# Reordering the last expert pass: its 32 remaining rows use a free PSUM bank and are scaled and stored ahead of the 128 main rows

A Trainium2 kernel in raw Bass, reviewed for correctness before it was run.

## The reference

~~~python
import numpy as np
import jax
import jax.numpy as jnp
def _softmax(x, axis=-1):
    return jax.nn.softmax(x, axis=axis)
def _gelu(x):
    return jax.nn.gelu(x, approximate=True)
def _silu(x):
    return jax.nn.silu(x)
def _sigmoid(x):
    return jax.nn.sigmoid(x)
def _layernorm(x, axis=-1, eps=1e-05):
    m = jnp.mean(x, axis=axis, keepdims=True)
    v = jnp.var(x, axis=axis, keepdims=True)
    return (x - m) / jnp.sqrt(v + eps)
def _scatter_add(tgt, idx, src, axis=0):
    return tgt.at[idx].add(src)
def _segment_sum(src, seg, n):
    return jax.ops.segment_sum(src, seg, n)
kernel_name = 'mk_decoder_postln_d1_seqx_r4_727fcc'
def setup_inputs(seed: int=0):
    np.random.seed(seed)
    _w = jnp.asarray
    def _rec_inputs():
        import jax
        import jax.numpy as jnp
        _rk = jax.random.key(seed)
        x = -0.0002928 + 1 * jax.random.normal(jax.random.fold_in(_rk, 1), (8, 256, 256), jnp.float32)
        _lenS = 256 - jax.random.randint(jax.random.fold_in(_rk, 7), (8,), 0, max(1, 256 // 4) + 1, jnp.int32)
        _lenS2 = 256 - jax.random.randint(jax.random.fold_in(_rk, 8), (8,), 0, max(1, 256 // 4) + 1, jnp.int32)
        _ctx_1024P = jax.random.normal(jax.random.fold_in(_rk, 11), (8, 16, 256), jnp.float32)
        _ctx_1024c = jax.random.dirichlet(jax.random.fold_in(_rk, 511), 0.3 * jnp.ones((16,), jnp.float32), (8, 256))
        _ctx_1024t = jnp.einsum('bsk,bkd->bsd', _ctx_1024c, _ctx_1024P)
        _ctx_1024t = _ctx_1024t * jax.lax.rsqrt(jnp.mean(jnp.square(_ctx_1024t)) + 1e-12) * 0.953939
        ctx_1024 = -1.39393e-06 + 0.999914 * (_ctx_1024t + 0.3 * jax.random.normal(jax.random.fold_in(_rk, 611), (8, 256, 256), jnp.float32))
        return (x, ctx_1024)
    x, ctx_1024 = _rec_inputs()
    def _L0_attn_setup():
        import jax, jax.numpy as jnp
        import numpy as np
        B, T, D = (2, 512, 256)
        H, W = (16, 64)
        HD = D // H
        key = jax.random.key(seed)
        ks = jax.random.split(key, 5)
        s = 0.02
        return {'x': jax.random.normal(ks[0], (B, T, D), dtype=jnp.float32), 'Wqkv': jax.random.normal(ks[1], (3 * D, D), dtype=jnp.float32) * s, 'bqkv': jax.random.normal(ks[2], (3 * D,), dtype=jnp.float32) * s, 'Wo': jax.random.normal(ks[3], (D, D), dtype=jnp.float32) * s, 'bo': jax.random.normal(ks[4], (D,), dtype=jnp.float32) * s}
    _L0_attn_all = _L0_attn_setup()
    _L0_attn_in = {k: v for k, v in _L0_attn_all.items() if k in ('Wqkv', 'bqkv', 'Wo', 'bo')}
    del _L0_attn_all
    def _L0_xattn_setup():
        import jax, jax.numpy as jnp
        import numpy as np
        NUM_HEADS = 16
        EMBED = 256
        ATTN = 256
        HEAD_DIM = ATTN // NUM_HEADS
        NEG = -2.0 ** 32 + 1.0
        LN_EPS = 1e-05
        def _layer_norm(x, gamma, beta):
            mu = jnp.mean(x, axis=-1, keepdims=True)
            var = jnp.mean(jnp.square(x - mu), axis=-1, keepdims=True)
            return (x - mu) * jax.lax.rsqrt(var + LN_EPS) * gamma + beta
        key = jax.random.key(seed)
        ks = jax.random.split(key, 12)
        B, S = (2, 512)
        scale_in = 1.0 / np.sqrt(EMBED)
        return {'query': jax.random.normal(ks[0], (B, S, EMBED), jnp.float32), 'key': jax.random.normal(ks[1], (B, S, EMBED), jnp.float32), 'value': jax.random.normal(ks[2], (B, S, EMBED), jnp.float32), 'Wq': jax.random.normal(ks[3], (EMBED, ATTN), jnp.float32) * scale_in, 'bq': jnp.zeros((ATTN,), jnp.float32), 'Wk': jax.random.normal(ks[4], (EMBED, ATTN), jnp.float32) * scale_in, 'bk': jnp.zeros((ATTN,), jnp.float32), 'Wv': jax.random.normal(ks[5], (EMBED, ATTN), jnp.float32) * scale_in, 'bv': jnp.zeros((ATTN,), jnp.float32), 'gamma': jnp.ones((ATTN,), jnp.float32), 'beta': jnp.zeros((ATTN,), jnp.float32)}
    _L0_xattn_all = _L0_xattn_setup()
    _L0_xattn_in = {k: v for k, v in _L0_xattn_all.items() if k in ('Wq', 'bq', 'Wk', 'bk', 'Wv', 'bv', 'gamma', 'beta')}
    del _L0_xattn_all
    def _L0_ffn_setup():
        import jax, jax.numpy as jnp
        import numpy as np
        NUM_GROUPS = 2
        EXPERT_CAPACITY = 160
        NUM_SELECTED = 2
        key = jax.random.key(seed)
        k1, k2, k3, k4 = jax.random.split(key, 4)
        B, S, H, E, F = (4, 512, 256, 8, 1024)
        return {'input_emb': jax.random.normal(k1, (B, S, H), dtype=jnp.float32), 'w_router': jax.random.normal(k2, (H, E), dtype=jnp.float32) * 0.02, 'wi': jax.random.normal(k3, (E, H, F), dtype=jnp.float32) * 0.02, 'wo': jax.random.normal(k4, (E, F, H), dtype=jnp.float32) * 0.02}
    _L0_ffn_all = _L0_ffn_setup()
    _L0_ffn_in = {k: v for k, v in _L0_ffn_all.items() if k in ('w_router', 'wi', 'wo')}
    del _L0_ffn_all
    return {'x': x, 'ctx_1024': ctx_1024, 'L0_attn_Wqkv': _L0_attn_in['Wqkv'], 'L0_attn_bqkv': _L0_attn_in['bqkv'], 'L0_attn_Wo': _L0_attn_in['Wo'], 'L0_attn_bo': _L0_attn_in['bo'], 'L0_xattn_Wq': _L0_xattn_in['Wq'], 'L0_xattn_bq': _L0_xattn_in['bq'], 'L0_xattn_Wk': _L0_xattn_in['Wk'], 'L0_xattn_bk': _L0_xattn_in['bk'], 'L0_xattn_Wv': _L0_xattn_in['Wv'], 'L0_xattn_bv': _L0_xattn_in['bv'], 'L0_xattn_gamma': _L0_xattn_in['gamma'], 'L0_xattn_beta': _L0_xattn_in['beta'], 'L0_ffn_w_router': _L0_ffn_in['w_router'], 'L0_ffn_wi': _L0_ffn_in['wi'], 'L0_ffn_wo': _L0_ffn_in['wo']}
def reference(x, ctx_1024, L0_attn_Wqkv, L0_attn_bqkv, L0_attn_Wo, L0_attn_bo, L0_xattn_Wq, L0_xattn_bq, L0_xattn_Wk, L0_xattn_bk, L0_xattn_Wv, L0_xattn_bv, L0_xattn_gamma, L0_xattn_beta, L0_ffn_w_router, L0_ffn_wi, L0_ffn_wo):
    import jax
    import jax.numpy as jnp
    def _L0_attn_ref(x, Wqkv, bqkv, Wo, bo):
        import jax, jax.numpy as jnp
        import numpy as np
        B, T, D = (2, 512, 256)
        H, W = (16, 64)
        HD = D // H
        b, t, d = x.shape
        qkv = x @ Wqkv.T + bqkv
        qkv = qkv.reshape(b, t, 3, H, HD)
        q = jnp.transpose(qkv[:, :, 0], (0, 2, 1, 3))
        k = jnp.transpose(qkv[:, :, 1], (0, 2, 1, 3))
        v = jnp.transpose(qkv[:, :, 2], (0, 2, 1, 3))
        scores = jnp.einsum('bhid,bhjd->bhij', q, k) / jnp.sqrt(jnp.float32(HD))
        i = jnp.arange(t)[:, None]
        j = jnp.arange(t)[None, :]
        mask = (j <= i) & (j >= i - (W - 1))
        scores = jnp.where(mask, scores, -jnp.inf)
        probs = jax.nn.softmax(scores, axis=-1)
        y = jnp.einsum('bhij,bhjd->bhid', probs, v)
        y = jnp.transpose(y, (0, 2, 1, 3)).reshape(b, t, d)
        return y @ Wo.T + bo
    def _L0_xattn_ref(query, key, value, Wq, bq, Wk, bk, Wv, bv, gamma, beta):
        import jax, jax.numpy as jnp
        import numpy as np
        NUM_HEADS = 16
        EMBED = 256
        ATTN = 256
        HEAD_DIM = ATTN // NUM_HEADS
        NEG = -2.0 ** 32 + 1.0
        LN_EPS = 1e-05
        def _layer_norm(x, gamma, beta):
            mu = jnp.mean(x, axis=-1, keepdims=True)
            var = jnp.mean(jnp.square(x - mu), axis=-1, keepdims=True)
            return (x - mu) * jax.lax.rsqrt(var + LN_EPS) * gamma + beta
        B, S, _ = query.shape
        H, D = (NUM_HEADS, HEAD_DIM)
        q = jax.nn.relu(query @ Wq + bq)
        k = jax.nn.relu(key @ Wk + bk)
        v = jax.nn.relu(value @ Wv + bv)
        qh = q.reshape(B, S, H, D)
        kh = k.reshape(B, S, H, D)
        vh = v.reshape(B, S, H, D)
        scores = jnp.einsum('bqhd,bkhd->bhqk', qh, kh) / jnp.sqrt(jnp.float32(D))
        causal = jnp.tril(jnp.ones((S, S), jnp.bool_))
        scores = jnp.where(causal[None, None], scores, jnp.float32(NEG))
        probs = jax.nn.softmax(scores, axis=-1)
        out = jnp.einsum('bhqk,bkhd->bqhd', probs, vh).reshape(B, S, H * D)
        out = out + q
        return _layer_norm(out, gamma, beta)
    def _L0_ffn_ref(input_emb, w_router, wi, wo):
        import jax, jax.numpy as jnp
        import numpy as np
        NUM_GROUPS = 2
        EXPERT_CAPACITY = 160
        NUM_SELECTED = 2
        B, S, H = input_emb.shape
        E = w_router.shape[1]
        G = NUM_GROUPS
        T = B * S // G
        C = EXPERT_CAPACITY
        K = NUM_SELECTED
        x = input_emb.reshape(G, T, H)
        router_logits = jnp.einsum('gth,he->gte', x.astype(jnp.float32), w_router.astype(jnp.float32))
        router_probs = jax.nn.softmax(router_logits, axis=-1)
        gate, idx = jax.lax.top_k(router_probs, K)
        mask = jax.nn.one_hot(idx, E, dtype=jnp.float32)
        mask_kt = jnp.swapaxes(mask, 1, 2).reshape(G, K * T, E)
        pos = jnp.cumsum(mask_kt, axis=1) * mask_kt - 1.0
        pos = jnp.swapaxes(pos.reshape(G, K, T, E), 1, 2)
        disp_k = jax.nn.one_hot(pos, C, dtype=jnp.float32) * mask[..., None]
        dispatch = disp_k.sum(axis=2)
        combine = jnp.einsum('gtk,gtkec->gtec', gate, disp_k)
        expert_in = jnp.einsum('gtec,gth->egch', dispatch, x)
        h = jax.nn.relu(jnp.einsum('egch,ehf->egcf', expert_in, wi))
        expert_out = jnp.einsum('egcf,efh->egch', h, wo)
        y = jnp.einsum('gtec,egch->gth', combine, expert_out)
        return y.reshape(B, S, H)
    x = _layernorm(x + _L0_attn_ref(x, L0_attn_Wqkv, L0_attn_bqkv, L0_attn_Wo, L0_attn_bo), axis=-1)
    x = _layernorm(x + _L0_xattn_ref(x, ctx_1024, ctx_1024, L0_xattn_Wq, L0_xattn_bq, L0_xattn_Wk, L0_xattn_bk, L0_xattn_Wv, L0_xattn_bv, L0_xattn_gamma, L0_xattn_beta), axis=-1)
    x = _layernorm(x + _L0_ffn_ref(x, L0_ffn_w_router, L0_ffn_wi, L0_ffn_wo), axis=-1)
    return x
_drawn_inputs = setup_inputs
def setup_inputs(seed=0):
    import zlib
    import numpy as np
    out = dict(_drawn_inputs(seed))
    spreads = {'L0_xattn_bq': (0.0, 0.1),
     'L0_xattn_bk': (0.0, 2.0),
     'L0_xattn_bv': (0.0, 0.1),
     'L0_xattn_gamma': (1.0, 0.2),
     'L0_xattn_beta': (0.0, 0.1)}
    factors = {'L0_attn_bqkv': 5.039}
    for name, (base, spread) in spreads.items():
        noise = np.random.default_rng([zlib.crc32(name.encode()), seed]).standard_normal(out[name].shape)
        drawn = base * np.exp(spread * noise) if base else spread * noise
        out[name] = jnp.asarray(drawn.astype(out[name].dtype))
    for name, factor in factors.items():
        out[name] = (out[name] * factor).astype(out[name].dtype)
    return out
~~~

## The kernel before

This version passed the check below.

Parts that the change does not touch are left out, as marked.

~~~python
from contextlib import ExitStack
import concourse.bass as bass
from concourse import mybir
F32 = mybir.dt.float32
BF16 = mybir.dt.bfloat16
U32 = mybir.dt.uint32
ALU = mybir.AluOpType
ACT = mybir.ActivationFunctionType
AX = mybir.AxisListType.X
P = 128
B, T, D = 8, 256, 256
H, HD, WIN = 16, 16, 64
C = D // P
HC = H // C
QT = T // P
NT = B * QT
G = H // 4
Q_SLOTS = (0, 1, 0, 1, 2, 0)
K_SLOTS = (0, 0, 1, 1, 0, 2)
SIDE = len(Q_SLOTS) * 16
KR = 6 * HD
MR = 3
KEYS0 = {"s": 192, "c": 256}
JOBS = 3 * G
E, TOPK, CAP, F = 8, 2, 160, 1024
GROUPS = 2
GB = B // GROUPS
GT = NT // GROUPS
FC = F // P
REST = CAP - P
ZW = 2 * D // 8
NG = E * TOPK * GT
ROW = D + 4
SQUARE = 32
ROW_BLOCKS = CAP // SQUARE
D_GROUPS = P // SQUARE
XE_LOADS = D_GROUPS + 2
TOKENS = NT * P
NO_TOKEN = 1e9
ID, GATE, ID4 = D, D + 1, D + 2
BAD = 4096.0
NEG = -3.0e38
EPS = 1e-5
UNITS = [("s", 0), ("s", 1), ("s", 2), ("s", 3), ("c", 0), ("s", 4), ("c", 1), ("s", 5), ("c", 2), ("s", 6), ("c", 3), ("s", 7),
         ("c", 4), ("c", 5), ("c", 6), ("c", 7)]
UNIT_OF = {u: k for k, u in enumerate(UNITS)}
PAIRS = 4
TOK = 3
X1S = 4
WSLOTS = 4
XES = 5
X_SLOT = (0, 1, 2, 3, 0, 1, 2, 0)
X_TURN = (1, 1, 1, 1, 2, 2, 2, 3)
X_BEFORE = {4: 0, 5: 1, 6: 2, 7: 4}
LOADS = ((-20, "x1"), (-19.9, "x2"), (-19.8, "wv"), (-19.7, "rows"), (-3, "one_s"), (-2, "one_c"), (11.52, "x3"), (11.58, "wo"),
         (24.7, "ck"), (24.75, "c0"), (24.8, "cq"), (38.3, "c1"), (38.4, "cv"), (50.1, "wr"))
CLEARS = (4, 5, 6, 7)
SOONER = {0: 5.1, 1: 3.4, 2: 2}
ROWS_BY_ACT = 12
CLOSING = {
# ... lines 61 to 63 left out
PASSES = [(e, 0) for e in range(E)] + [(e, 1) for e in reversed(range(E))]
# ... lines 65 to 148 left out
PLAN = in_order()
WORK_SEGS = ("QS", "KS", "VS", "KC", "XC", "QC", "VC", "FQ", "XR", "RT", "MT", "YA", "YB", "Y2", "WO", "GP", "H0", "H1", "H2", "EY")
WB = 3
WORK_TURN = {seg[0:2]: (i % WB, i // WB) for i, seg in enumerate(seg for seg in PLAN if seg[0] in WORK_SEGS)}
# ... lines 153 to 157 left out
def attention_and_experts(nc: bass.Bass, a, out):
    with ExitStack() as ctx:
        def sb(name, shape, dt=F32):
            return ctx.enter_context(nc.sbuf_tensor(name, shape, dt))
        def sem(name):
            return ctx.enter_context(nc.semaphore(name))
        def sems(name, n):
            return [sem(f"{name}{i}") for i in range(n)]
        work = [ctx.enter_context(nc.psum_tensor(f"work{i}", [P, 512], F32)) for i in range(WB)]
        nat = [ctx.enter_context(nc.psum_tensor(f"nat{i}", [P, 512], F32)) for i in range(2)]
        byk = [ctx.enter_context(nc.psum_tensor(f"byk{i}", [P, 512], F32)) for i in range(2)]
        pv = ctx.enter_context(nc.psum_tensor("pv", [P, 512], F32))
# ... lines 170 to 198 left out
        PAIR_U = H * T
# ... lines 200 to 250 left out
        for i in range(WSLOTS):
            at = i * PAIR_U
            wi.append(arena[:, at:at + C * F].rearrange("p (c n) -> p c n", c=C))
            wo.append(arena[:, at + C * F:at + PAIR_U].rearrange("p (c n) -> p c n", c=FC))
        hT = [flat(xT, "s c t")[:, 0:FC * CAP].rearrange("p (f t) -> p f t", f=FC), flat(ws, "c n")[:, 0:FC * CAP].rearrange("p (f t) -> p f t", f=FC)]
        staged = [flat(vone["s"], "s t h d")[:, i * 2 * ROW:(i + 1) * 2 * ROW] for i in range(3)]
        staged += [flat(parts["q"], "s n c t").bitcast(F32)[:, i * 2 * ROW:(i + 1) * 2 * ROW] for i in range(2)]
        IN_BLOCKS = ROW_BLOCKS * C * SQUARE
        xe = [tile[:, 0:IN_BLOCKS].rearrange("p (b d) -> p b d", b=ROW_BLOCKS) for tile in staged]
        about = [tile[:, IN_BLOCKS:IN_BLOCKS + 2 * (ROW - D)].rearrange("p (t m) -> p t m", t=2) for tile in staged]
        xeT = [flat(tile, "c t")[:, 0:C * CAP].rearrange("p (c t) -> p c t", c=C) for tile in (woT, yn_T)]
        ye = [r["s"], ynat["s"]]
        old_ctx = flat(cT, "s c t")
        last_stats = old_ctx[:, 0:NT * 6].rearrange("p (t s) -> p t s", s=6)
        last_mv = old_ctx[:, NT * 6:NT * 8].rearrange("p (t s) -> p t s", s=2)
        last_rstd, last_log, last_newton, last_shift = (old_ctx[:, NT * i:NT * (i + 1)] for i in (8, 9, 10, 11))
        x_dram = nc.dram_tensor("expert_x", [E * GROUPS * CAP, ROW], F32).ap()
        y_dram = nc.dram_tensor("token_y", [TOKENS + P + P // 4, D], F32).ap()
        ws_in = sem("ws_in"); bias_in = sem("bias_in"); w_s_v_in = sem("w_s_v_in"); rows_in = sem("rows_in"); w_s_o_in = sem("w_s_o_in")
        wc_in = {n: sem(f"w_c_{n}_in") for n in "qkv"}; wr_in = sem("wr_in"); xres_in = sems("xres_in", B)
        x_in = sems("x_in", TOK + 1); c_in = sems("c_in", TOK)
        cleared = sem("cleared"); zeros_ready = sem("zeros_ready")
        ident_ready = sem("ident_ready"); masks_ready = sem("masks_ready"); pool_consts = sem("pool_consts"); ones_in = sems("ones_in", PAIRS)
        v_ones = sem("v_ones"); eps_ready = sem("eps_ready")
        work_full = sems("work_full", WB); work_free = sems("work_free", WB)
        nat_full = sems("nat_full", 2); nat_free = sems("nat_free", 2)
        byk_full = sems("byk_full", 2); exp_ready = sem("exp_ready")
        pv_full = sem("pv_full"); yT_ready = sem("yT_ready")
        part0 = {side: sem(f"part0_{side}") for side in "qk"}
        split = {side: sem(f"split_{side}") for side in "qk"}
        stacked = {side: sems(f"stacked_{side}", PAIRS) for side in "qk"}
        v_sum = sem("v_sum"); v_ready = sem("v_ready")
        mp_ready = sem("mp_ready"); m_rows = sems("m_rows", 2)
        xb_ready = sem("xb_ready"); ynat_ready = sem("ynat_ready")
        x1_ready = sem("x1_ready"); x1b_ready = sem("x1b_ready"); x2_ready = sem("x2_ready")
        var_ready = {n: sem(f"var_ready_{n}") for n in ("s", "c", "out")}
        lnv_ready = {n: sem(f"lnv_ready_{n}") for n in ("s", "c", "out")}
        rstd_ready = {n: sem(f"rstd_ready_{n}") for n in ("s", "c", "out")}
        dve_seq = sem("dve_seq"); pool_seq = sem("pool_seq")
        routed = sem("routed"); gates_ready = sem("gates_ready"); diff_ready = sem("diff_ready"); expd_ready = sem("expd_ready")
        choice_ready = sem("choice_ready"); ids_ready = sem("ids_ready")
        x2_stored = sem("x2_stored"); numbered = sem("numbered"); pool_cols = sem("pool_cols"); shift_ready = sem("shift_ready"); targets = sem("targets"); first_rows = sem("first_rows"); last_scaled = sem("last_scaled")
        put_done = [sems(f"put_done{k}_", 2) for k in range(TOPK)]
        wi_in = sems("wi_in", WSLOTS); wo_in = sems("wo_in", WSLOTS); xe_in = sems("xe_in", XES); xt_ready = sem("xt_ready")
        y_stored = sems("y_stored", 2); got_in = sems("got_in", GB)
        out_ready = sem("out_ready"); out_stored = sem("out_stored")
        def wait(eng, semaphore, value):
            if value > 0:
                eng.wait_ge(semaphore, value)
        def computed(eng, name, k):
            b, n = WORK_TURN[name, k]
            eng.wait_ge(work_full[b], n + 1)
            return work[b]
        def emptied(eng, name, k):
            b, n = WORK_TURN[name, k]
            eng.wait_ge(work_free[b], n + 1)
        def released(name, k):
            return work_free[WORK_TURN[name, k][0]]
        def last_t(eng, k):
            eng.wait_ge(byk_full[(JOBS - 1) % 2], (JOBS * k + JOBS - 1) // 2 + 1)
        def rows_of_maxima(k):
            return mT[0:MR * H, k % 2, :]
        def walk(handlers):
            for name, k, n in PLAN:
                f = handlers.get(name)
                if f is not None:
                    layer, b = UNITS[k]
                    f(k, n, layer, b)
        def x_T(b):
            return xT[:, X_SLOT[b], :, :] if X_SLOT[b] < TOK else cT[:, TOK - 1, :, :]
        block = ctx.enter_context(nc.Block())
        @block.sync
        def _(sp):
# ... lines 324 to 344 left out
            def side_k(k, n, layer, b):
                stack_side("k", k)
                if k < PAIRS:
                    if k == 0:
                        sp.wait_ge(pool_cols, 1)
                    sp.dma_start(stack["k", k][KR:KR + MR, :, :].rearrange("p h t -> p (h t)").rearrange("p (a b) -> p a b", b=P),
                                 onesb[0:MR, :].unsqueeze(1).broadcast_to([MR, H * T // P, P])).then_inc(ones_in[k], 16)
# ... lines 352 to 356 left out
            def EL(x, _, layer, b):
# ... lines 358 to 368 left out
                if x >= XES:
                    sp.wait_ge(xt_ready, x - XES + 1)
                    sp.wait_ge(y_stored[(x - XES) % 2], 32 * ((x - XES) // 2 + 1))
                by_block = x_dram[row:row + CAP, :].rearrange("(b r) d -> r b d", r=SQUARE)
                for g in range(D_GROUPS):
# ... lines 374 to 379 left out
            def XS(k, n, layer, b):
                sp.wait_ge(x2_ready, b + 1)
                sp.dma_start(y_v[:, b * QT:(b + 1) * QT, :], xres[:, b * QT:(b + 1) * QT, 0:D]).then_inc(x2_stored, 16)
            def FL(n, c, layer, _):
                b = n * GB + c
                if c == 0:
                    for i in range(2):
                        sp.wait_ge(y_stored[i], 32 * (E // 2) * (n + 1))
                sp.dma_start(xres[:, b * QT:(b + 1) * QT, 0:D], y_v[:, b * QT:(b + 1) * QT, :]).then_inc(got_in[c], 16)
            def FS(n, c, layer, _):
                b = n * GB + c
                sp.wait_ge(out_ready, b + 1)
                if b == B - 1:
                    sp.wait_ge(last_scaled, 1)
                sp.dma_start(out_v[:, b * QT:(b + 1) * QT, :], xres[:, b * QT:(b + 1) * QT, 0:D]).then_inc(out_stored, 16)
            walk({"LX": LX, "LC": LC, "SQ": side_q, "SC": side_q, "SK": side_k, "CK": side_k, "MT": MT, "EL": EL, "XS": XS, "FL": FL, "FS": FS})
            sp.wait_ge(out_stored, 16 * B)
        @block.tensor
        def _(pe):
            def work_job(name, k, emit):
                b, n = WORK_TURN[name, k]
                wait(pe, work_free[b], n)
                emit(work[b]).then_inc(work_full[b], 1)
            def transposes(bank, srcs):
                for i, src in enumerate(srcs):
# ... lines 405 to 455 left out
            def N(k, j, layer, b):
# ... lines 457 to 462 left out
                job = JOBS * k + j
                wait(pe, nat_free[job % 2], job // 2)
                g, i = divmod(j, 3)
                bank = nat[job % 2]
# ... lines 467 to 474 left out
            def MT(k, n, layer, b):
                pe.wait_ge(mp_ready, k + 1)
                def emit(bank):
                    o = bank[:, :].bitcast(BF16)
                    for t in range(QT):
# ... lines 480 to 499 left out
            def PV(k, g, layer, b):
                pe.wait_ge(exp_ready, JOBS * k + 3 * g + 3)
                if g == 0:
                    if layer == "s":
# ... lines 504 to 537 left out
            def RT(k, n, layer, b):
                if b == 0:
                    pe.wait_ge(wr_in, 16)
                emptied(pe, "XR", k)
                def emit(bank):
                    for t in range(QT):
                        for c in range(C):
                            last = nc.tensor.matmul(bank[:, t * 8:(t + 1) * 8], x2_T[:, c, t * P:(t + 1) * P], wr[:, c, :],
                                                    start=(c == 0), stop=(c == C - 1))
                    return last
                work_job("RT", k, emit)
            def GP(n, _, layer, b):
                pe.wait_ge(pool_consts, 1)
                pe.wait_ge(choice_ready, n + 1)
                def emit(bank):
                    nc.tensor.matmul(bank[:, 0:NG], tri[:, :], choice[:, n, :], start=True, stop=True)
                    return nc.tensor.matmul(bank[:, NG:2 * NG], onesb[:, :], choice[:, n, :], start=False, stop=True, skip_group_check=True)
                work_job("GP", n, emit)
            def hidden(name, features):
                def handle(x, _, layer, b):
                    e, n = PASSES[x]
                    if name == "H0":
                        pe.wait_ge(wi_in[e % WSLOTS], 16 * weight_turn(e, n))
                        pe.wait_ge(xt_ready, x + 1)
                    def emit(bank):
                        for i, f in enumerate(features):
                            for c in range(C):
                                mm = nc.tensor.matmul(bank[:, i * CAP:(i + 1) * CAP], wi[e % WSLOTS][:, c, f * P:(f + 1) * P],
                                                      xeT[x % 2][:, c, :], start=(c == 0), stop=(c == C - 1))
                        return mm
                    work_job(name, x, emit)
                return handle
            def EY(x, _, layer, b):
                e, n = PASSES[x]
                pe.wait_ge(wo_in[e % WSLOTS], 16 * weight_turn(e, n))
                for name in ("H0", "H1", "H2"):
                    emptied(pe, name, x)
                def emit(bank):
                    for f in range(FC):
                        nc.tensor.matmul(bank[:, 0:D], hT[x % 2][:, f, 0:P], wo[e % WSLOTS][:, f, :], start=(f == 0), stop=(f == FC - 1))
                    for f in range(FC):
                        for j in range(4):
                            mm = nc.tensor.matmul(bank[32 * j:32 * j + REST, D:D + ZW], hT[x % 2][:, f, P:CAP],
                                                  wo[e % WSLOTS][:, f, j * ZW:(j + 1) * ZW], start=(f == 0), stop=(f == FC - 1),
                                                  skip_group_check=True)
                    return mm
                work_job("EY", x, emit)
            pe.wait_ge(ident_ready, 1)
            walk({"QS": QS, "KS": KS, "VS": VS, "KC": KC, "VC": VC, "XC": XC, "QC": QC, "N": N, "MT": MT, "T": T_, "PV": PV,
                  "YA": Y1("YA", 0), "YB": Y1("YB", 1), "FQ": FQ, "Y2": Y2, "WO": WO, "XR": XR, "RT": RT, "GP": GP,
                  "H0": hidden("H0", range(0, 3)), "H1": hidden("H1", range(3, 6)), "H2": hidden("H2", range(6, 8)), "EY": EY})
        @block.scalar
        def _(act):
            nc.scalar.preload_act_table_set("natural_log_exp_and_others")
            def two(bank):
                return bank[:, :].rearrange("p (a b) -> p a b", a=2)
            def biased(dst, name, k, first, func):
                bank = computed(act, name, k)
                for m in range(C):
                    last = nc.scalar.activation(dst[:, m, :], bank[:, m * T:(m + 1) * T], func, bias=bias[:, first + m:first + m + 1])
                return last
            def parts_free(side, k):
                if k >= 2:
                    act.wait_ge(stacked[side][(k - 2) % PAIRS], SIDE * ((k - 2) // PAIRS + 1))
            def QS(k, n, layer, b):
                if b == 0:
                    act.wait_ge(bias_in, 16)
                parts_free("q", k)
                biased(parts["q"][:, k % 2, 0, :, :], "QS", k, 0, ACT.Identity).then_inc(part0["q"], 1)
            def KS(k, n, layer, b):
                parts_free("k", k)
                biased(parts["k"][:, k % 2, 0, :, :], "KS", k, C, ACT.Identity).then_inc(part0["k"], 1)
            def QC(k, n, layer, b):
# ... lines 611 to 613 left out
                biased(parts["q"][:, k % 2, 0, :, :], "QC", k, 2 * C, ACT.Relu).then_inc(part0["q"], 1)
                biased(fq[:, b % X1S, :, :], "QC", k, 2 * C, ACT.Relu).then_inc(released("QC", k), 1)
            def KC(k, n, layer, b):
                parts_free("k", k)
                if b > 0:
                    act.wait_ge(split["k"], UNIT_OF["c", b - 1] + 1)
                biased(parts["k"][:, k % 2, 0, :, :], "KC", k, 3 * C, ACT.Relu).then_inc(part0["k"], 1)
                biased(fk[:, :, :], "KC", k, 3 * C, ACT.Relu).then_inc(released("KC", k), 1)
            def copy_out(name, dst, prior=None):
                def handle(k, n, layer, b):
                    bank = computed(act, name, k)
                    if prior is not None and b > 0:
                        computed(act, prior, UNIT_OF[layer, b - 1])
                    nc.scalar.activation(dst[:, :, :], two(bank), ACT.Copy).then_inc(released(name, k), 1)
                return handle
            def MT(k, n, layer, b):
                bank = computed(act, "MT", k)
                wait(act, m_rows[k % 2], 16 * (k // 2))
                nc.scalar.activation(mT[:, k % 2, :], bank[0:MR * H, :].bitcast(BF16)[:, 0:T], ACT.Copy).then_inc(released("MT", k), 1)
                if k < ROWS_BY_ACT:
                    emptied(act, "MT", k)
# ... lines 635 to 696 left out
            def WL(i, n, layer, b):
# ... lines 698 to 702 left out
                nc.scalar.dma_start(wi[slot_of], a["ffn_wi"][e]).then_inc(wi_in[slot_of], 16)
                nc.scalar.dma_start(wo[slot_of], a["ffn_wo"][e]).then_inc(wo_in[slot_of], 16)
            def clear(k, n, layer, b):
                if b in CLEARS:
# ... lines 707 to 710 left out
                    nc.scalar.dma_start(x_dram.rearrange("(p n) d -> p n d", p=P)[:, at:at + part, :],
                                        no_rows.unsqueeze(1).broadcast_to([P, part, ROW])).then_inc(cleared, 16)
            def hidden(name, features):
                def handle(x, _, layer, b):
                    bank = computed(act, name, x)
# ... lines 716 to 718 left out
                    nc.scalar.activation(hT[x % 2][:, features[0]:features[-1] + 1, :],
                                         bank[:, 0:n * CAP].rearrange("p (f t) -> p f t", f=n), ACT.Relu).then_inc(released(name, x), 1)
                return handle
            def FR(n, c, layer, _):
# ... lines 723 to 725 left out
            def FN(n, c, layer, _):
                b = n * GB + c
                act.wait_ge(shift_ready, b + 1)
                for t in range(b * QT, (b + 1) * QT - (b == B - 1)):
                    last = nc.scalar.activation(xres[:, t, 0:D], xres[:, t, 0:D], ACT.Identity, bias=last_shift[:, t:t + 1],
# ... lines 731 to 736 left out
        def _(dve):
            V = nc.vector
# ... lines 739 to 744 left out
            V.memset(mp[:, :, :, :], 0.0)
            def split_psum(side, name, k, b, first, rest):
                wait(dve, split[side], k)
                dve.wait_ge(part0[side], k + 1)
# ... lines 749 to 752 left out
                for m in range(C):
                    i = V.scalar_tensor_tensor(out=rest[:, m, :], in0=bank[:, m * T:(m + 1) * T], scalar=bias[:, first + m:first + m + 1],
                                               in1=p[0][:, m, :], op0=ALU.add, op1=ALU.subtract)
                i.then_inc(released(name, k), 1)
                emptied(dve, name, k)
                link(V.tensor_copy(p[1], rest[:, :, :]))
                V.tensor_tensor(p[2], rest[:, :, :], p[1], ALU.subtract).then_inc(split[side], 1)
            def SQ(k, n, layer, b):
                split_psum("q", "QS", k, b, 0, resq)
# ... lines 762 to 782 left out
            def VS(k, n, layer, b):
                v_out("VS", k, layer, b).then_inc(released("VS", k), 1)
            def VC(k, n, layer, b):
                v_out("VC", k, layer, b).then_inc(released("VC", k), 1)
            def N(k, j, layer, b):
                job = JOBS * k + j
# ... lines 789 to 793 left out
                else:
                    w = KEYS0[layer]
                    dst = negm[:, k % 2, 1, 4 * g + 2 * i - 2:4 * g + 2 * i]
                    src = bank[:, 0:2 * w].rearrange("p (h k) -> p h k", h=2)
                V.tensor_reduce(dst, src, AX, ALU.max, negate=True).then_inc(nat_free[job % 2], 1)
            def MP(k, n, layer, b):
                for i in range(2):
                    dve.wait_ge(nat_free[i], JOBS // 2 * (k + 1))
                if k >= 2:
                    computed(dve, "MT", k - 2)
# ... lines 804 to 822 left out
            def Y1(name, t):
                def handle(k, n, layer, b):
# ... lines 825 to 829 left out
                    i = V.tensor_tensor(ynat[layer][:, t, :].rearrange("p (h d) -> p h d", h=H), y[:, :, 0:HD],
                                        rec[:, t, :].unsqueeze(2).broadcast_to([P, H, HD]), ALU.mult)
                    i.then_inc(released(name, k), 1)
                    if layer == "s" and t == QT - 1:
                        emptied(dve, "YA", k)
# ... lines 835 to 837 left out
            def FQ(k, n, layer, b):
# ... lines 839 to 841 left out
                for t in range(QT):
# ... lines 843 to 845 left out
                    i = V.tensor_tensor(o, q, y, ALU.add)
                i.then_inc(released("FQ", k), 1)
                emptied(dve, "FQ", k)
                moments("c")
# ... lines 850 to 872 left out
            def WO(k, n, layer, b):
                bank = computed(dve, "WO", k)
                dve.wait_ge(xb_ready, b + 1)
                V.tensor_tensor(r["s"][:, :, :], bank[:, :].rearrange("p (t d) -> p t d", t=QT), xres[:, b * QT:(b + 1) * QT, 0:D],
                                ALU.add).then_inc(released("WO", k), 1)
                emptied(dve, "WO", k)
                moments("s")
# ... lines 880 to 882 left out
            def RT(k, n, layer, b):
                bank = computed(dve, "RT", k)
                V.tensor_copy(logits[:, b * QT:(b + 1) * QT, :], bank[:, 0:QT * 8].rearrange("p (t e) -> p t e", t=QT))\
                    .then_inc(released("RT", k), 1)
            def GA(n, _, layer, b):
                emptied(dve, "RT", UNIT_OF["c", (n + 1) * GB - 1])
                if n == 0:
                    dve.wait_ge(cleared, 16 * len(CLEARS))
                tiles = slice(n * GT, (n + 1) * GT)
                for t in range(n * GT, (n + 1) * GT):
# ... lines 893 to 909 left out
            def GC(n, _, layer, b):
                bank = computed(dve, "GP", n)
                upto, sums = bank[:, 0:NG], bank[:, NG:2 * NG]
                link(V.tensor_tensor_scan(before[:, :], goes_on[:, :], sums, 0.0, ALU.mult, ALU.add))
                link(V.tensor_tensor(before[:, :], before[:, :], sums, ALU.subtract))
                i = V.tensor_tensor(before[:, :], before[:, :], upto, ALU.add)
                i.then_inc(released("GP", n), 1)
                emptied(dve, "GP", n)
                link(V.tensor_tensor(before[:, :], before[:, :], choice[:, n, :], ALU.mult))
                link(V.tensor_reduce(pos[:, n, :], before[:, :].rearrange("p (e kt) -> p kt e", e=E), AX, ALU.add))
                V.tensor_scalar(late[:, n, :], pos[:, n, :], float(CAP), BAD, ALU.is_gt, ALU.mult)
                link(V.tensor_tensor(slot[:, n, :], slot[:, n, :], pos[:, n, :], ALU.add))
                link(V.tensor_tensor(slot[:, n, :], slot[:, n, :], late[:, n, :], ALU.add))
                V.tensor_copy(put[:, n * TOPK * GT:(n + 1) * TOPK * GT], slot[:, n, :]).then_inc(routed, 1)
            def GD(n, _, layer, b):
# ... lines 925 to 927 left out
                link(V.reciprocal(esum[:, tiles], esum[:, tiles]))
                V.tensor_tensor(gates[:, tiles, :], expd[:, tiles, 0:TOPK], esum[:, tiles].unsqueeze(2).broadcast_to([P, GT, TOPK]), ALU.mult)\
                    .then_inc(gates_ready, 1)
            def XT(x, _, layer, b):
                dve.wait_ge(xe_in[x % XES], XE_LOADS * 16 * (x // XES + 1))
                if x == 0:
                    computed(dve, "WO", UNIT_OF["s", B - 1])
                if x >= 2:
                    computed(dve, "H2", x - 2)
                V.transpose(xeT[x % 2].rearrange("p c (b r) -> p b c r", r=SQUARE), xe[x % XES].rearrange("p b (c d) -> p b c d", c=C)).then_inc(xt_ready, 1)
            def H1(x, _, layer, b):
                bank = computed(dve, "H1", x)
                if x >= 2:
                    computed(dve, "EY", x - 2)
                V.tensor_scalar(hT[x % 2][:, 3:6, :], bank[:, 0:3 * CAP].rearrange("p (f t) -> p f t", f=3), 0.0, None, ALU.max)\
                    .then_inc(released("H1", x), 1)
            def EV(x, _, layer, b):
                if x >= 2:
                    dve.wait_ge(y_stored[x % 2], 32 * (x // 2))
                x_e = about[x % XES]
                if x == 0:
                    dve.wait_ge(pool_cols, 1)
                V.tensor_scalar(target[:, x % 2, 0:1], x_e[:, 0, ID - D:ID - D + 1], spare[:, 0:1], None, ALU.min)
                V.tensor_scalar(target[:, x % 2, 1:2], x_e[:, 1, ID4 - D:ID4 - D + 1], quarter[:, :], spare[:, 1:2], ALU.add, ALU.min).then_inc(targets, 1)
                bank = computed(dve, "EY", x)
                V.tensor_scalar(ye[x % 2][:, 0, :], bank[:, 0:D], x_e[:, 0, GATE - D:GATE - D + 1], None, ALU.mult).then_inc(first_rows, 1)
                V.tensor_scalar(ye[x % 2][:, 1, 0:ZW], bank[:, D:D + ZW], x_e[:, 1, GATE - D:GATE - D + 1], None, ALU.mult)\
                    .then_inc(released("EY", x), 1)
            def FM(n, c, layer, _):
                b = n * GB + c
                dve.wait_ge(got_in[c], 16 * (n + 1))
                tiles = range(b * QT, (b + 1) * QT)
                for t in tiles:
                    i = V.bn_stats(last_stats[:, t, :], xres[:, t, 0:D])
                link(i)
                for t in tiles:
                    i = V.bn_aggr(last_mv[:, t, :], last_stats[:, t, :])
                i.then_inc(var_ready["out"], 1)
            def FF(n, c, layer, _):
                b = n * GB + c
                dve.wait_ge(rstd_ready["out"], b + 1)
                tiles = slice(b * QT, (b + 1) * QT)
                newton_step(last_rstd[:, tiles], last_mv[:, tiles, 1], last_newton[:, tiles])
                V.scalar_tensor_tensor(out=last_shift[:, tiles], in0=last_mv[:, tiles, 0], scalar=-1.0, in1=last_rstd[:, tiles],
                                       op0=ALU.mult, op1=ALU.mult).then_inc(shift_ready, 1)
                if b == B - 1:
                    V.tensor_scalar(xres[:, NT - 1, 0:D], xres[:, NT - 1, 0:D], last_mv[:, NT - 1, 0:1], last_rstd[:, NT - 1:NT],
                                    ALU.subtract, ALU.mult).then_inc(last_scaled, 1)
            walk({"LD": LD, "SQ": SQ, "SK": SK, "SC": SC, "VS": VS, "VC": VC, "N": N, "MP": MP, "YA": Y1("YA", 0), "YB": Y1("YB", 1),
                  "FQ": FQ, "L1": L1, "L2": L2, "WO": WO, "L3": L3, "RT": RT, "GA": GA, "GC": GC, "GD": GD,
                  "XT": XT, "H1": H1, "EV": EV, "FM": FM, "FF": FF})
        @block.gpsimd
        def _(pool):
            g_ = nc.gpsimd
            seq = [0]
            def link(ins):
                seq[0] += 1
                ins.then_inc(pool_seq, 1)
                pool.wait_ge(pool_seq, seq[0])
            def keep(m, base, cm, step):
                return g_.affine_select(out=m[:, :, :], in_=m[:, :, :], compare_op=ALU.is_ge, fill=NEG, base=base,
# ... lines 989 to 1012 left out
            link(g_.iota(spare[:, 1:2], [[0, 1]], base=4 * (TOKENS + P), channel_multiplier=1, allow_small_or_imprecise_dtypes=True))
            g_.memset(onesb[:, :], 1.0).then_inc(pool_cols, 1)
            g_.memset(tri[:, :], 1.0)
            g_.memset(goes_on[:, :], 1.0)
# ... lines 1017 to 1024 left out
            g_.iota(xres[:, :, ID4:ID4 + 1], [[4 * P, NT], [0, 1]], base=0, channel_multiplier=4, allow_small_or_imprecise_dtypes=True)\
                .then_inc(numbered, 1)
            def put_gates(tile, tiles, k):
                g_.tensor_copy(xres[:, tile:tile + tiles, GATE], gates[:, tile:tile + tiles, k]).then_inc(ids_ready, 1)
            def CK(k, n, layer, b):
                pool.wait_ge(part0["k"], k + 1)
                emptied(pool, "KC", k)
                wait(pool, split["k"], k)
                p = [parts["k"][:, k % 2, i, :, :] for i in range(3)]
                link(g_.tensor_tensor(resk[:, :, :], fk[:, :, :], p[0], ALU.subtract))
                link(g_.tensor_copy(p[1], resk[:, :, :]))
                g_.tensor_tensor(p[2], resk[:, :, :], p[1], ALU.subtract).then_inc(split["k"], 1)
            def XB(k, n, layer, b):
                pool.wait_ge(xres_in[b], 16)
                if b == 0:
                    pool.wait_ge(rows_in, 16)
                x_b = xres[:, b * QT:(b + 1) * QT, 0:D]
                g_.tensor_tensor(x_b, x_b, bo.unsqueeze(1).broadcast_to([P, QT, D]), ALU.add).then_inc(xb_ready, 1)
            def XA(k, n, layer, b):
                pool.wait_ge(x1_ready, b + 1)
                computed(pool, "XC", k)
                x1_b = x1[:, b % X1S, :, :]
                g_.tensor_tensor(x1_b, x1_b, beta.unsqueeze(1).broadcast_to([P, QT, D]), ALU.add).then_inc(x1b_ready, 1)
            def VC(k, n, layer, b):
                emptied(pool, "VC", k)
                v = vone["c"][:, b % 2, :, :, 0:HD]
                g_.tensor_scalar(v, v, 0.0, None, ALU.max).then_inc(v_ready, 1)
            def GS(n, i, layer, b):
                k, j = divmod(i, GT)
                half = j // (GT // 2)
                tile = n * GT + j
                if i == 0:
                    pool.wait_ge(routed, n + 1)
                    pool.wait_ge(gates_ready, n + 1)
                    pool.wait_ge(x2_ready, GB * (n + 1))
                    if n == 0:
                        pool.wait_ge(numbered, 1)
                        pool.wait_ge(cleared, 16 * len(CLEARS))
                    put_gates(tile, GT, 0)
                    pool.wait_ge(ids_ready, 3 * n + 1)
                if k == 1 and j % (GT // 2) == 0:
                    pool.wait_ge(put_done[0][half], GT // 2 * 16 * (n + 1))
                    put_gates(tile, GT // 2, 1)
                    pool.wait_ge(ids_ready, 3 * n + half + 2)
                col = n * (TOPK * GT) + i
                pool.indirect_dma_start(out=x_dram, out_offset=bass.IndirectOffsetOnAxis(ap=put[:, col:col + 1], axis=0),
                                        in_=xres[:, tile, :], in_offset=None, bounds_check=E * GROUPS * CAP - 1, oob_is_err=False)\
                    .then_inc(put_done[k][half], 16)
            def ES(x, _, layer, b):
                pool.wait_ge(first_rows, x + 1)
                pool.wait_ge(targets, x + 1)
                if x % E == 0:
                    pool.wait_ge(x2_stored, 16 * GB * (x // E + 1))
                if x > 0:
                    pool.wait_ge(y_stored[(x - 1) % 2], 32 * ((x - 1) // 2 + 1))
                pool.indirect_dma_start(out=y_dram, out_offset=bass.IndirectOffsetOnAxis(ap=target[:, x % 2, 0:1], axis=0),
                                        in_=ye[x % 2][:, 0, :], in_offset=None, compute_op=ALU.add).then_inc(y_stored[x % 2], 16)
                emptied(pool, "EY", x)
                pool.indirect_dma_start(out=y_dram.rearrange("n (j d) -> (n j) d", j=4),
                                        out_offset=bass.IndirectOffsetOnAxis(ap=target[:, x % 2, 1:2], axis=0),
                                        in_=ye[x % 2][:, 1, 0:ZW], in_offset=None, compute_op=ALU.add).then_inc(y_stored[x % 2], 16)
            walk({"CK": CK, "XB": XB, "XA": XA, "VC": VC, "GS": GS, "ES": ES})
def by_partition(a):
    import numpy as np
    n, m = a.shape
    return np.ascontiguousarray(a.reshape(n // P, P, m).transpose(1, 0, 2))
def by_block_of_32(a):
    import numpy as np
    m = a.shape[1]
    return np.ascontiguousarray(a.reshape(D_GROUPS, C, SQUARE, m).transpose(0, 2, 1, 3).reshape(P, C, m))
def by_place_in_head(a):
    import numpy as np
    shape = a.shape[:-1]
    return np.ascontiguousarray(np.moveaxis(a.reshape(shape + (HC, C, HD)), (-3, -2, -1), (-1, -3, -2)).reshape(shape + (D,)))
def laid_out(i):
    import numpy as np
    w, bqkv = i["L0_attn_Wqkv"].T, i["L0_attn_bqkv"]
    biases = [by_place_in_head(v).reshape(C, P) for v in (bqkv[0:D], bqkv[D:2 * D], i["L0_xattn_bq"], i["L0_xattn_bk"])]
    return {
        "x": i["x"],
        "x_T": np.ascontiguousarray(i["x"].reshape(B, T, C, P).transpose(0, 3, 2, 1)),
        "ctx_T": np.ascontiguousarray(i["ctx_1024"].reshape(B, T, C, P).transpose(0, 3, 2, 1)),
        "w_s_qk": by_partition(np.concatenate([by_place_in_head(w[:, 0:D]), by_place_in_head(w[:, D:2 * D])], axis=1)),
        "w_s_v": by_partition(w[:, 2 * D:3 * D]),
        "w_s_o": by_partition(i["L0_attn_Wo"].T),
# ... lines 1110 to 1118 left out
def kernel(**inputs):
# ... lines 1120 to 1124 left out
    for name, array in laid_out({name: np.asarray(array) for name, array in inputs.items()}).items():
        arrays[f"in_{name}"] = np.ascontiguousarray(array)
        a[name] = nc.dram_tensor(f"in_{name}", array.shape, mybir.dt.from_np(array.dtype), kind="ExternalInput").ap()
    out = nc.dram_tensor("out", [B, T, D], F32, kind="ExternalOutput").ap()
# ... lines 1129 to 1132 left out
~~~

## The change

The change shortens the tail after the last of the sixteen expert passes. The tensor engine starts the 128-row output product while the last part of the hidden layer is still being evacuated. It then computes the 32 remaining rows into `nat[0]`, a bank that attention no longer needs, and finishes the 128 rows. The vector engine scales the remaining rows and the Pool queue scatters them while the main product completes, so only one scale and one scatter follow the last matmul.

~~~diff
--- before.py
+++ after.py
@@ -288,9 +288,9 @@
         rstd_ready = {n: sem(f"rstd_ready_{n}") for n in ("s", "c", "out")}
         dve_seq = sem("dve_seq"); pool_seq = sem("pool_seq")
         routed = sem("routed"); gates_ready = sem("gates_ready"); diff_ready = sem("diff_ready"); expd_ready = sem("expd_ready")
         choice_ready = sem("choice_ready"); ids_ready = sem("ids_ready")
-        x2_stored = sem("x2_stored"); numbered = sem("numbered"); pool_cols = sem("pool_cols"); shift_ready = sem("shift_ready"); targets = sem("targets"); first_rows = sem("first_rows"); last_scaled = sem("last_scaled")
+        x2_stored = sem("x2_stored"); numbered = sem("numbered"); pool_cols = sem("pool_cols"); shift_ready = sem("shift_ready"); targets = sem("targets"); first_rows = sem("first_rows"); last_rest = sem("last_rest"); rest_scaled = sem("rest_scaled"); last_scaled = sem("last_scaled")
         put_done = [sems(f"put_done{k}_", 2) for k in range(TOPK)]
         wi_in = sems("wi_in", WSLOTS); wo_in = sems("wo_in", WSLOTS); xe_in = sems("xe_in", XES); xt_ready = sem("xt_ready")
         y_stored = sems("y_stored", 2); got_in = sems("got_in", GB)
         out_ready = sem("out_ready"); out_stored = sem("out_stored")
@@ -568,20 +568,33 @@
                     work_job(name, x, emit)
                 return handle
             def EY(x, _, layer, b):
                 e, n = PASSES[x]
+                last = x == len(PASSES) - 1
                 pe.wait_ge(wo_in[e % WSLOTS], 16 * weight_turn(e, n))
-                for name in ("H0", "H1", "H2"):
+                for name in ("H0", "H1") if last else ("H0", "H1", "H2"):
                     emptied(pe, name, x)
-                def emit(bank):
-                    for f in range(FC):
-                        nc.tensor.matmul(bank[:, 0:D], hT[x % 2][:, f, 0:P], wo[e % WSLOTS][:, f, :], start=(f == 0), stop=(f == FC - 1))
+                def rows_128(bank, features):
+                    for f in features:
+                        mm = nc.tensor.matmul(bank[:, 0:D], hT[x % 2][:, f, 0:P], wo[e % WSLOTS][:, f, :], start=(f == 0), stop=(f == FC - 1),
+                                              skip_group_check=True)
+                    return mm
+                def rows_32(bank, at):
                     for f in range(FC):
                         for j in range(4):
-                            mm = nc.tensor.matmul(bank[32 * j:32 * j + REST, D:D + ZW], hT[x % 2][:, f, P:CAP],
+                            mm = nc.tensor.matmul(bank[32 * j:32 * j + REST, at:at + ZW], hT[x % 2][:, f, P:CAP],
                                                   wo[e % WSLOTS][:, f, j * ZW:(j + 1) * ZW], start=(f == 0), stop=(f == FC - 1),
                                                   skip_group_check=True)
                     return mm
+                def emit(bank):
+                    if last:
+                        rows_128(bank, range(0, 3))
+                        emptied(pe, "H2", x)
+                        pe.wait_ge(nat_free[0], JOBS * len(UNITS) // 2)
+                        rows_32(nat[0], 0).then_inc(last_rest, 1)
+                        return rows_128(bank, range(3, FC))
+                    rows_128(bank, range(FC))
+                    return rows_32(bank, D)
                 work_job("EY", x, emit)
             pe.wait_ge(ident_ready, 1)
             walk({"QS": QS, "KS": KS, "VS": VS, "KC": KC, "VC": VC, "XC": XC, "QC": QC, "N": N, "MT": MT, "T": T_, "PV": PV,
                   "YA": Y1("YA", 0), "YB": Y1("YB", 1), "FQ": FQ, "Y2": Y2, "WO": WO, "XR": XR, "RT": RT, "GP": GP,
@@ -948,12 +961,18 @@
                 if x == 0:
                     dve.wait_ge(pool_cols, 1)
                 V.tensor_scalar(target[:, x % 2, 0:1], x_e[:, 0, ID - D:ID - D + 1], spare[:, 0:1], None, ALU.min)
                 V.tensor_scalar(target[:, x % 2, 1:2], x_e[:, 1, ID4 - D:ID4 - D + 1], quarter[:, :], spare[:, 1:2], ALU.add, ALU.min).then_inc(targets, 1)
+                def rest(bank, at):
+                    return V.tensor_scalar(ye[x % 2][:, 1, 0:ZW], bank[:, at:at + ZW], x_e[:, 1, GATE - D:GATE - D + 1], None, ALU.mult)
+                if x == len(PASSES) - 1:
+                    dve.wait_ge(last_rest, 1)
+                    rest(nat[0], 0).then_inc(rest_scaled, 1)
                 bank = computed(dve, "EY", x)
-                V.tensor_scalar(ye[x % 2][:, 0, :], bank[:, 0:D], x_e[:, 0, GATE - D:GATE - D + 1], None, ALU.mult).then_inc(first_rows, 1)
-                V.tensor_scalar(ye[x % 2][:, 1, 0:ZW], bank[:, D:D + ZW], x_e[:, 1, GATE - D:GATE - D + 1], None, ALU.mult)\
-                    .then_inc(released("EY", x), 1)
+                first = V.tensor_scalar(ye[x % 2][:, 0, :], bank[:, 0:D], x_e[:, 0, GATE - D:GATE - D + 1], None, ALU.mult)
+                first.then_inc(first_rows, 1)
+                if x < len(PASSES) - 1:
+                    rest(bank, D).then_inc(released("EY", x), 1)
             def FM(n, c, layer, _):
                 b = n * GB + c
                 dve.wait_ge(got_in[c], 16 * (n + 1))
                 tiles = range(b * QT, (b + 1) * QT)
@@ -1070,20 +1089,30 @@
                 pool.indirect_dma_start(out=x_dram, out_offset=bass.IndirectOffsetOnAxis(ap=put[:, col:col + 1], axis=0),
                                         in_=xres[:, tile, :], in_offset=None, bounds_check=E * GROUPS * CAP - 1, oob_is_err=False)\
                     .then_inc(put_done[k][half], 16)
             def ES(x, _, layer, b):
-                pool.wait_ge(first_rows, x + 1)
+                last = x == len(PASSES) - 1
+                def rows_128():
+                    pool.wait_ge(first_rows, x + 1)
+                    pool.indirect_dma_start(out=y_dram, out_offset=bass.IndirectOffsetOnAxis(ap=target[:, x % 2, 0:1], axis=0),
+                                            in_=ye[x % 2][:, 0, :], in_offset=None, compute_op=ALU.add).then_inc(y_stored[x % 2], 16)
+                def rows_32():
+                    pool.indirect_dma_start(out=y_dram.rearrange("n (j d) -> (n j) d", j=4),
+                                            out_offset=bass.IndirectOffsetOnAxis(ap=target[:, x % 2, 1:2], axis=0),
+                                            in_=ye[x % 2][:, 1, 0:ZW], in_offset=None, compute_op=ALU.add).then_inc(y_stored[x % 2], 16)
                 pool.wait_ge(targets, x + 1)
                 if x % E == 0:
                     pool.wait_ge(x2_stored, 16 * GB * (x // E + 1))
                 if x > 0:
                     pool.wait_ge(y_stored[(x - 1) % 2], 32 * ((x - 1) // 2 + 1))
-                pool.indirect_dma_start(out=y_dram, out_offset=bass.IndirectOffsetOnAxis(ap=target[:, x % 2, 0:1], axis=0),
-                                        in_=ye[x % 2][:, 0, :], in_offset=None, compute_op=ALU.add).then_inc(y_stored[x % 2], 16)
-                emptied(pool, "EY", x)
-                pool.indirect_dma_start(out=y_dram.rearrange("n (j d) -> (n j) d", j=4),
-                                        out_offset=bass.IndirectOffsetOnAxis(ap=target[:, x % 2, 1:2], axis=0),
-                                        in_=ye[x % 2][:, 1, 0:ZW], in_offset=None, compute_op=ALU.add).then_inc(y_stored[x % 2], 16)
+                if last:
+                    pool.wait_ge(rest_scaled, 1)
+                    rows_32()
+                    rows_128()
+                else:
+                    rows_128()
+                    emptied(pool, "EY", x)
+                    rows_32()
             walk({"CK": CK, "XB": XB, "XA": XA, "VC": VC, "GS": GS, "ES": ES})
 def by_partition(a):
     import numpy as np
     n, m = a.shape
~~~

## The check

The check is the build for the chip, then a run in the instruction-level simulator with its race detector on. The run must end, and the outputs must be finite and agree with the reference within bounds. The ways it can end:

A. it passes
B. a data race: two accesses to the same memory (SBUF, PSUM or DRAM) that nothing orders, a PSUM bank conflict among them
C. a semaphore race: a wait that different increments can meet, or an increment or clear that is not ordered with a wait and can change what the wait sees
D. deadlock or hang: instructions wait on each other for ever, whether the build finds the cycle, the simulator stops, or the run times out
E. NaN or inf turns up in an output or on the way
F. wrong values: finite, but they differ from the reference by more than the check allows
G. a read of memory that was never written or still holds another tile's data, or an access out of bounds
H. the build refuses the kernel: no space, an operand or instruction that the hardware rules do not allow, or a check of the builder such as low-precision accumulation
I. the chip stops the program with an error

## The review, before the run

With 16 passes, the new path runs only for `x == 15`, on odd parity: `hT[1]`, `ye[1]`, `target[:, 1]`, `y_stored[1]`.

**Borrowed bank `nat[0]` (least trusted).** Attention jobs alternate between the two `nat` tensors. `JOBS` is 12 and there are 16 units, so there are 192 jobs, 96 of them even. Each job's `tensor_reduce` increments `nat_free[job % 2]` once, so `nat_free[0]` ends at 96. The new wait is `JOBS * len(UNITS) // 2` = 96, so every earlier vector read has finished and the value is reachable. No shown code uses the bank afterwards. The eight `[P, 512]` F32 PSUM tensors (3 work, 2 nat, 2 byk, 1 pv) each fill one bank, so no other engine works in this one.

**Handing `nat[0]` to the vector engine.** `rows_32(nat[0], 0).then_inc(last_rest, 1)` is attached to the last matmul, and matmuls complete in order. The vector engine waits for `last_rest` 1 before reading. The four column tiles write all 128 partitions of columns 0:64, exactly what is read. Meanwhile the tensor engine writes a work bank.

**Split accumulation.** Features 0–2 start the work-bank group, eight features of 32-row matmuls go to another bank, then features 3–7 continue with `start=False`. The PSUM page of the Trainium skill says a start clears written bits only in its own bank and the quadrants it writes. The starts in `nat[0]` therefore leave the open sum alone. `skip_group_check=True` covers the interleaving. Feature order is unchanged, so the numerics are too.

**Hidden layer.** `H0` and `H1` are awaited before features 0–2 are read. `emptied(pe, "H2", x)` comes before `rows_32`, which reads all eight, and before features 3–7. While the first three run, the scalar engine may write features 6–7 of `hT[1]`; the ranges are disjoint.

**Work semaphores.** `work_job` still waits for the bank's earlier users. The returned matmul is the last `rows_128` one, so `work_full` follows both products. Pass 15 no longer increments `released("EY", 15)`. Its only visible waiter was Pool's `emptied(pool, "EY", x)`, now confined to the other branch. No later work job remains in the final sections.

**`ye[1]` and `target`.** EV first waits for `y_stored[1]` at 32·7 = 224, so all seven earlier odd passes have been stored. The remaining rows go to `ye[1][:, 1, 0:ZW]` and the main rows to `ye[1][:, 0, :]`. Pool waits for `targets` 16 and `rest_scaled` 1 before the first scatter, and for `first_rows` 16 before the second. Both target columns precede the `targets` increment in vector order, as before.

**DRAM accumulation.** Pool still waits for pass 14's stores before either scatter. The two scatters of one pass could already overlap. Real tokens appear once per expert, and empty slots use separate row and quarter-row spares. Swapping the order creates no new overlap. Both still add 16 to `y_stored[1]`, so the final value is 8·32 = 256, which `FL` awaits.

**Deadlock.** The tensor engine needs `H0` and `H2` from the scalar engine, `H1` from the vector engine, and the old `nat` releases. None depends on EV(15). EV(15) already needed the whole EY job, so waiting for `last_rest` adds no cycle. Moving `first_rows` later in ES changes only the order of independent waits.

**Other passes.** The matmul order, the scaling order and the release on the second scale are as before.

**Build.** Two semaphores bring the visible total to about 124. The conditional tuple in the `for` is legal Python. Shapes and partition starts match the old forms.

The remaining risk is an omitted line that uses `nat[0]` or waits for the dropped release; the visible accounting makes that unlikely.

Chances: A 93%, B 2%, C 0.5%, D 1.5%, E 0.3%, F 1%, G 0.4%, H 1%, I 0.3%.

Forecast: A

## The result

The version passed the check. It also gave the right result on a Trainium2 chip.

## An earlier try

An earlier version of this change failed with a data race:

~~~text
PsumBankConflict: PSUM bank conflict (core 0): DVE READ(work2) and the earlier PE WRITE(work2) both use PSUM bank 2, partitions 0-31, and nothing orders them: the earlier instruction is PE instruction #3364 and engine DVE is only synchronized with PE instructions through #3359. Two engines may not access one 2048-byte PSUM bank within the same 32-partition quadrant at the same time, reads included and whether or not their bytes overlap (here partitions 0-127 on PE and 0-127 on DVE): the bank is one single-ported RAM per partition and the hardware does not arbitrate. On trn2 the NEFF runs to completion and NRT reports TRAINIUM_NC_ERROR_TYPE_PSUM_COLLISION (NRT_EXEC_COMPLETED_WITH_ERR, code 1004), a colliding read can return corrupted data and a colliding Activation or DVE write is mostly dropped; measured for every pairing of a PE write, an Activation read or write and a DVE read or write in one block, clean across quadrants and across banks. Order the two with a semaphore wait, or put them on different banks. (neuron-cc's scheduler fences such pairs, in a pass concourse does not run; Tile serializes the accesses to each PSUM bank.)
[cut]
~~~

From that version to this one:

~~~diff
--- before.py
+++ after.py
@@ -572,33 +572,34 @@
                 last = x == len(PASSES) - 1
                 pe.wait_ge(wo_in[e % WSLOTS], 16 * weight_turn(e, n))
                 for name in ("H0", "H1") if last else ("H0", "H1", "H2"):
                     emptied(pe, name, x)
                 def rows_128(bank, features):
                     for f in features:
                         mm = nc.tensor.matmul(bank[:, 0:D], hT[x % 2][:, f, 0:P], wo[e % WSLOTS][:, f, :], start=(f == 0), stop=(f == FC - 1),
                                               skip_group_check=True)
                     return mm
-                def rows_32(bank):
+                def rows_32(bank, at):
                     for f in range(FC):
                         for j in range(4):
-                            mm = nc.tensor.matmul(bank[32 * j:32 * j + REST, D:D + ZW], hT[x % 2][:, f, P:CAP],
+                            mm = nc.tensor.matmul(bank[32 * j:32 * j + REST, at:at + ZW], hT[x % 2][:, f, P:CAP],
                                                   wo[e % WSLOTS][:, f, j * ZW:(j + 1) * ZW], start=(f == 0), stop=(f == FC - 1),
                                                   skip_group_check=True)
                     return mm
                 def emit(bank):
                     if last:
                         rows_128(bank, range(0, 3))
                         emptied(pe, "H2", x)
-                        rows_32(bank).then_inc(last_rest, 1)
+                        pe.wait_ge(nat_free[0], JOBS * len(UNITS) // 2)
+                        rows_32(nat[0], 0).then_inc(last_rest, 1)
                         return rows_128(bank, range(3, FC))
                     rows_128(bank, range(FC))
-                    return rows_32(bank)
+                    return rows_32(bank, D)
                 work_job("EY", x, emit)
             pe.wait_ge(ident_ready, 1)
             walk({"QS": QS, "KS": KS, "VS": VS, "KC": KC, "VC": VC, "XC": XC, "QC": QC, "N": N, "MT": MT, "T": T_, "PV": PV,
                   "YA": Y1("YA", 0), "YB": Y1("YB", 1), "FQ": FQ, "Y2": Y2, "WO": WO, "XR": XR, "RT": RT, "GP": GP,
                   "H0": hidden("H0", range(0, 3)), "H1": hidden("H1", range(3, 6)), "H2": hidden("H2", range(6, 8)), "EY": EY})
         @block.scalar
         def _(act):
             nc.scalar.preload_act_table_set("natural_log_exp_and_others")
             def two(bank):
@@ -955,28 +956,28 @@
                     .then_inc(released("H1", x), 1)
             def EV(x, _, layer, b):
                 if x >= 2:
                     dve.wait_ge(y_stored[x % 2], 32 * (x // 2))
                 x_e = about[x % XES]
                 if x == 0:
                     dve.wait_ge(pool_cols, 1)
                 V.tensor_scalar(target[:, x % 2, 0:1], x_e[:, 0, ID - D:ID - D + 1], spare[:, 0:1], None, ALU.min)
                 V.tensor_scalar(target[:, x % 2, 1:2], x_e[:, 1, ID4 - D:ID4 - D + 1], quarter[:, :], spare[:, 1:2], ALU.add, ALU.min).then_inc(targets, 1)
-                def rest(bank):
-                    return V.tensor_scalar(ye[x % 2][:, 1, 0:ZW], bank[:, D:D + ZW], x_e[:, 1, GATE - D:GATE - D + 1], None, ALU.mult)
+                def rest(bank, at):
+                    return V.tensor_scalar(ye[x % 2][:, 1, 0:ZW], bank[:, at:at + ZW], x_e[:, 1, GATE - D:GATE - D + 1], None, ALU.mult)
                 if x == len(PASSES) - 1:
                     dve.wait_ge(last_rest, 1)
-                    rest(work[WORK_TURN["EY", x][0]]).then_inc(rest_scaled, 1)
+                    rest(nat[0], 0).then_inc(rest_scaled, 1)
                 bank = computed(dve, "EY", x)
                 first = V.tensor_scalar(ye[x % 2][:, 0, :], bank[:, 0:D], x_e[:, 0, GATE - D:GATE - D + 1], None, ALU.mult)
                 first.then_inc(first_rows, 1)
                 if x < len(PASSES) - 1:
-                    rest(bank).then_inc(released("EY", x), 1)
+                    rest(bank, D).then_inc(released("EY", x), 1)
             def FM(n, c, layer, _):
                 b = n * GB + c
                 dve.wait_ge(got_in[c], 16 * (n + 1))
                 tiles = range(b * QT, (b + 1) * QT)
                 for t in tiles:
                     i = V.bn_stats(last_stats[:, t, :], xres[:, t, 0:D])
                 link(i)
                 for t in tiles:
                     i = V.bn_aggr(last_mv[:, t, :], last_stats[:, t, :])
~~~

## Which parts matter

Each of these was run through the same check:

- the change without its part at lines 952 to 955 (from `bank = computed(dve, "EY", x)`) of the kernel before: deadlocked ("DeadlockException: Deadlock detected! / simulate(): machine quiescent with 29 timeline(s) still parked — deadlock: /   core 0 I-497: parked on SemWait { wait: SyncWait { sync_type: semaphore, id: 217, ant_name: Some("y_stored1"), wait_mode: sem_ge_imm, wait_value: Some(256), wait_reg: None }, receive_overhead_ns: 0 }")

## Why

The new order of products, scales and scatters runs only for `x == 15`. Its riskiest step is letting the vector engine read the remaining rows while the tensor engine still works on the main rows.

**The bank.** The tensor engine issues features 0–2 of the main product, then `rows_32(nat[0], 0).then_inc(last_rest, 1)`, then features 3–7 into the work bank. The vector engine waits for `last_rest` and reads `nat[0]`. Both may then be busy, but on different banks.

The earlier try decides this point. It put the 32 rows in the work bank and read them with `rest(work[WORK_TURN["EY", x][0]])` after the same `last_rest` increment. The detector reported `DVE READ(work2)` against a PE write that nothing ordered. The vector engine was synchronized through PE #3359, and the offending write was #3364. Five matmuls follow `last_rest` in that code, one for each of features 3–7, so the gap of five fits the resumed product if each matmul is one instruction. Disjoint columns did not help, because the rule goes by bank and quadrant.

**The open sum.** By the Trainium skill's page "PSUM — Partial Sum Buffer", a start matmul clears the written bits of its whole bank in the quadrants it writes. In the earlier try, the four column tiles of `rows_32` at `f == 0` covered all four quadrants of the bank that held the partial sum of features 0–2. Feature 3 would then have overwritten that sum instead of adding to it. So the try had a second fault that its first error hid (not run as a separate failure). Moving to `nat[0]` removes both: the starts now clear bits in another bank.

**The borrowed bank's old readers.** There are 192 attention jobs, of which 96 use `nat[0]`. `pe.wait_ge(nat_free[0], JOBS * len(UNITS) // 2)` asks for exactly 96. The increments shown could not meet a larger number (not run). The wait may repeat an order that already exists: `MP` waits for the same count on the vector engine, and the tensor engine's `MT` waits for `mp_ready`, whose increment is in lines left out. Leaving the wait out was not run.

**The new handoff.** In code order, Pool's `ES` for pass 15 meets `pool.wait_ge(rest_scaled, 1)` before either scatter. Later in the plan, SP's `FL` for group 1 waits for 32·4·2 = 256 on `y_stored[1]`. With the old lines of `EV` put back, nothing increments `rest_scaled`. Pool therefore holds back both scatters, and `y_stored[1]` stays at 7·32 = 224. The run without that part deadlocked, and the one wait printed is on `y_stored1` for 256. Pool's own parked wait is inferred from the code.

**The dropped release.** Pass 15 no longer increments `released("EY", 15)`. `ES` had to move `emptied(pool, "EY", x)` into the other branch. Had it stayed on the common path, Pool would have waited for ever (not run). The passing run shows that no left-out line needs that increment.

**The hidden layer.** `emptied(pe, "H2", x)` stands before `rows_32`, which reads all eight features, and after only features 0–2 have been read. Moving it below `rows_32` would leave the read of features 6 and 7 unordered with the scalar engine's write (not run).

**The output halves.** `rest` writes `ye[1][:, 1, 0:ZW]` and the main scale writes `ye[1][:, 0, :]`, so the early scatter does not read what the vector engine is writing. Each scatter still adds 16 to `y_stored[1]`.

No run here measures whether the tail became shorter.

## On a chip

This version did run on a Trainium2 chip and gave the right result, so its values there do not rest on the simulator alone. By the Trainium skill's page "DMA: Bandwidth & Descriptors", overlapping accumulating DMAs to the same bytes can lose an addition; between the two scatters of pass 15, safety against that rests on the code sending them to distinct rows and quarter-rows, and against the scatters of pass 14 on Pool's wait for `y_stored[0]`. Nothing shown gives the time gained.

## The review in hindsight

The forecast was right. The step that decided it was comparing banks instead of columns: the review noted that the vector engine reads `nat[0]` while "the tensor engine writes a work bank", and that the starts in `nat[0]` leave the open sum alone. Those two points cover the earlier try's reported conflict and the lost partial sum it would also have had.

Counting `nat_free[0]` to 96, and finding that the only visible waiter for the dropped `released("EY", 15)` had moved into the other branch, closed two possible hangs. Naming `nat[0]` as the place deserving least trust was well aimed, since the earlier try failed over the choice of bank.

One small gap remains. The review treats the new `nat_free[0]` wait as the line that protects the bank, without noticing that `MP` waits for the same count and that the tensor engine's `MT` waits for `mp_ready`, so that the order may already have existed. This does not affect the forecast.

## What to carry to other kernels

When a change lets one engine read part of a PSUM result while the tensor engine goes on with another part, check that the two parts share no bank and quadrant; disjoint columns of one bank in the same quadrant still conflict. Before interleaving two accumulation groups, check that no start matmul of one falls in a bank and quadrant where the other is still open. When a handoff gets its own semaphore, find its increment for each path that waits for it, and find every waiter of any increment that the path no longer makes.
